# A change to a kernel

A Trainium2 kernel in Tile. Each change is traced through the code before it is run; then its result is given, and at the end why.

## The inputs

From the reference program:

~~~python
kernel_name = 'mk_adaln_d1_jaxref_r4_bd4b18'
~~~

The reference program's inputs, by name, type and shape:

~~~text
L0_attn_x: float32 [8, 1024, 256]
L0_attn_A: float32 [256, 256]
L0_attn_B: float32 [256, 256]
L0_attn_C: float32 [256, 256]
L0_attn_gamma: float32 [256]
L0_attn_beta: float32 [256]
L0_ffn_wf: float32 [256, 256]
L0_ffn_uf: float32 [256, 256]
L0_ffn_bf: float32 [256]
L0_ffn_wi: float32 [256, 256]
L0_ffn_ui: float32 [256, 256]
L0_ffn_bi: float32 [256]
L0_ffn_wc: float32 [256, 256]
L0_ffn_uc: float32 [256, 256]
L0_ffn_bc: float32 [256]
L0_ffn_wo: float32 [256, 256]
L0_ffn_uo: float32 [256, 256]
L0_ffn_bo: float32 [256]
L0_ffn_in_c: float32 [256]
L0_c: float32 [8, 256]
L0_wmod: float32 [256, 1536]
~~~

## The kernel

This version passes the check below. Parts that the changes do not touch are left out, as marked.

~~~python
from collections import deque
from contextlib import ExitStack
import concourse.bass as bass
import concourse.tile as tile
from concourse import mybir
from concourse.masks import make_identity
from concourse._compat import with_exitstack
F32 = mybir.dt.float32
I32 = mybir.dt.int32
AF = mybir.ActivationFunctionType
ALU = mybir.AluOpType
AX = mybir.AxisListType
PSUM = bass.MemoryType.PSUM
DRAM = bass.MemoryType.DRAM
P = 128
NB = 8
S = 1024
D = 256
KC = D // P
J = 16
L = S // J
WARM = 52
UNIT = 8
GROUP = 16
NGROUP = L // GROUP
TOL = 2.0 ** -20
EPS = 1e-5
IDLE = 3
FLOOR = 0.25
W32 = 32
Q = P // W32
@with_exitstack
def adaln_kernel(
    ctx: ExitStack,
    tc: tile.TileContext,
    x: bass.AP,
# ... lines 37 to 50 left out
    wo: bass.AP,
    uo: bass.AP,
    bo: bass.AP,
    in_c: bass.AP,
    c: bass.AP,
    wmod: bass.AP,
    out: bass.AP,
):
    nc = tc.nc
    ctx.enter_context(tc.manual_schedule())
    const = ctx.enter_context(tc.tile_pool(name="const", bufs=1))
    big = ctx.enter_context(tc.tile_pool(name="big", bufs=1))
    ld = ctx.enter_context(tc.tile_pool(name="ld", bufs=6))
    late = ctx.enter_context(tc.tile_pool(name="late", bufs=1))
    gates_p = ctx.enter_context(tc.tile_pool(name="gates_p", bufs=5))
    cpool = ctx.enter_context(tc.tile_pool(name="cpool", bufs=2))
    small = ctx.enter_context(tc.tile_pool(name="small", bufs=3))
    dram = ctx.enter_context(tc.tile_pool(name="dram", bufs=1, space=DRAM))
    psum = ctx.enter_context(tc.tile_pool(name="psum", bufs=1, space=PSUM))
    rings = {"rec": deque(["r0", "r1"]), "mm": deque(["m0", "m1", "m2"]), "gate": deque(["y0", "y1", "y2"])}
    def shaped(t, shape):
        n = 1
        for v in shape[1:]:
            n *= v
        t = t[: shape[0], :n]
        return t.rearrange("p (a b) -> p a b", a=shape[1]) if len(shape) == 3 else t
    def bank_at(place, shape, name):
        return shaped(psum.tile([P, 512], F32, tag=place, name=name), shape)
    def bank(shape, name, tag="mm"):
        ring = rings[tag]
        ring.rotate(-1)
        return bank_at(ring[-1], shape, name)
    def rec_bank(wide=False):
        return bank([P, KC, NB * J], "rec", "mm" if wide else "rec")
    def load_tile(name):
        return ld.tile([P, 2, D], F32, tag="ld", name=name)
    T = big.tile([P, KC, NB, L * J], F32, name="T")
    H = big.tile([P, KC, NB, L * J], F32, name="H")
    E = big.tile([P, KC, NB, J + 1], F32, name="E")
    def at_step(s):
        return slice(s * J, (s + 1) * J)
    idle = gates_p.tile([P, 2, D], F32, tag="gate", name="idle")
    nc.vector.memset(idle[:, 0, :], 0.0)
    idle_ps = bank([P, D], "idle_ps", "rec")
    def idle_mm():
        nc.tensor.matmul(idle_ps, idle[:, 0, :P], idle[:, 0, :], start=True, stop=True)
    for _ in range(IDLE):
        idle_mm()
    ident = const.tile([P, P], F32, name="ident")
    make_identity(nc, ident)
    mhalf = const.tile([P, 4], F32, name="mhalf")
    nc.gpsimd.memset(mhalf, -0.5)
    ones = const.tile([P, 1], F32, name="ones")
    nc.gpsimd.memset(ones, 1.0)
    nc.gpsimd.memset(E, 0.0)
    wT = {n: const.tile([P, KC, D], F32, name=f"{n}T") for n in
          ("A", "B", "C", "wf", "uf", "wi", "ui", "wc", "uc", "wo", "uo")}
    bias = {n: const.tile([P, KC], F32, name=f"{n}_col") for n in ("bf", "bi", "bc", "in_c")}
    first = {n: const.tile([P, KC], F32, name=f"{n}_first") for n in ("bf", "bi", "bc")}
    bo_bc = const.tile([P, D], F32, name="bo_bc")
    mods = const.tile([P, 4, NB], F32, name="mods")
    spare = const.tile([P, 6, 4, D], F32, name="spare")
    scT = const.tile([P, KC, NB], F32, name="scT")
    scR = const.tile([P, KC, P], F32, name="scR")
    rows = dram.tile([NB, 3, D], F32, name="rows")
    h1_rows = dram.tile([NB, S, D], F32, name="h1_rows")
    h2_rows = dram.tile([NGROUP * NB, Q, P, 2 * D // Q], F32, name="h2_rows")
    def unit_rows(t, b, u):
        rows = t[b].rearrange("(j s) d -> j s d", j=J)[:, u * UNIT : (u + 1) * UNIT]
        return rows if u >= 2 * (NGROUP - 1) else rows.rearrange("j s d -> s j d")
    def by_step(t):
        return t.rearrange("b (j s) d -> (b j) s d", j=J)
    def x_place(u):
        spots = {2: (0, 2), 3: (0, 3), 4: (1, 3)}
        if u == 0:
            return [gates_p.tile([P, 2, D], F32, tag="gate", name="x0") for _ in range(4)]
        if u == 1:
            return [cpool.tile([P, 2, D], F32, tag="c", name="x1") for _ in range(2)]
        if u in spots:
            k, pair = spots[u]
            t = H[:, k, :, pair * 2 * P : (pair + 1) * 2 * P]
        else:
            return [spare[:, 2 * (u - 5) + i] for i in range(2)]
        return [t[:, :4, :], t[:, 4:, :]]
    flat = spare[:, :3].rearrange("p u r d -> p (u r d)").rearrange("p (n m) -> p n m", m=P)
    sums = {n: flat[:, 4 * i : 4 * i + 4, :] for i, n in enumerate(("wi", "ui", "wc", "uc", "wf", "uf"))}
    h_sums = [spare[:, 3, 2 * i : 2 * i + 2, :].rearrange("p r (b m) -> p (r b) m", b=2) for i in range(2)]
    c_sums = spare[:, 4, 0:2, :].rearrange("p r (b m) -> p (r b) m", b=2)
    gb_rows = [spare[:, 4, 2 + i, :] for i in range(2)]
    ga_rows = [spare[:, 5, 2 * i : 2 * i + 2, :] for i in range(2)]
    def load_mod(col, queue):
        w = load_tile(f"wm_{col}")
        queue.dma_start(w, wmod[:, col * D : (col + 1) * D].rearrange("(k p) j -> p k j", p=P))
        return w
    def load_weight(src, name, queue):
        w = load_tile(f"{name}_nat")
        queue.dma_start(w, src.rearrange("(o p) i -> p o i", p=P))
        return w
    def silu_c():
        pair = load_tile("c_sb")
        c_sb, sig = pair[:NB, 0, :], pair[:NB, 1, :]
        nc.scalar.dma_start(c_sb, c)
        return c_sb, sig
    def silu_t(c_sb, sig):
        nc.scalar.activation(sig, c_sb, AF.Sigmoid)
        nc.vector.tensor_tensor(sig, c_sb, sig, ALU.mult)
        ps = bank([P, KC, NB], "scT_ps")
        for k in range(KC):
            nc.tensor.transpose(ps[:, k, :], sig[:, k * P : (k + 1) * P], ident[:NB, :NB])
        idle_mm()
        nc.vector.tensor_copy(
            scR.rearrange("p k (b j) -> p k b j", b=NB),
            ps.unsqueeze(3).to_broadcast([P, KC, NB, J]),
        )
        nc.scalar.copy(scT, ps)
    def mod_rows(w, i):
        ps = bank([P, D], f"row_ps_{i}", "gate")
        for k in range(KC):
            nc.tensor.matmul(ps, scR[:, k, :], w[:, k, :], start=(k == 0), stop=(k == KC - 1))
        if i == 0:
            nc.scalar.copy(row_mod[:, 0, :], ps)
        else:
            nc.scalar.add(row_mod[:, 1, :], ps, 1.0)
    def mod_cols(w, i, j0):
        ps = bank([P, 2, NB], f"mod_ps_{i}", "gate")
        for o in range(KC):
# ... lines 177 to 181 left out
            if o == KC - 1:
# ... lines 183 to 185 left out
                else:
                    nc.scalar.add(dst, ps, 1.0)
            yield 4
    def gate_rows(wa, wb, gm):
        ps = bank([NB, 2, D], "gate_ps", "rec")
        for g, w in enumerate((wa, wb)):
            for k in range(KC):
                nc.tensor.matmul(
                    ps[:, g, :], scT[:, k, :], w[:, k, :], start=(k == 0), stop=(k == KC - 1)
                )
        sgn, mag = load_tile("sgn")[:NB, :, :], load_tile("mag")[:NB, :, :]
        nc.vector.tensor_scalar(sgn, ps, 0.0, 2.0, ALU.is_ge, ALU.mult)
        nc.vector.tensor_scalar(sgn, sgn, -1.0, None, ALU.add)
# ... lines 199 to 207 left out
    def weight_sums(name):
        w, z = wT[name], sums[name]
        a11, a21, a12, a22 = (w[:, k, m * P : (m + 1) * P] for k in range(KC) for m in range(2))
        for dst, a, b, op in ((z[:, 0, :], a21, a22, ALU.add), (z[:, 1, :], z[:, 0, :], a11, ALU.subtract),
                              (z[:, 2, :], a11, a21, ALU.subtract), (z[:, 3, :], a12, z[:, 1, :], ALU.subtract)):
            nc.gpsimd.tensor_tensor(dst, a, b, op)
    def token_sums(engine, dst, v):
        engine.tensor_tensor(
            dst[:, 0:2, :], v[:, :, P:], v[:, 0, :].rearrange("p (n c) -> p n c", n=2), ALU.subtract
        )
        engine.tensor_tensor(dst[:, 2, :], v[:, 1, P:], dst[:, 0, :], ALU.subtract)
        engine.tensor_tensor(dst[:, 3, :], v[:, 1, :P], dst[:, 2, :], ALU.subtract)
    def transposed(name, w, tag, copy=None):
        ps = bank([P, KC, D], f"{name}_ps", tag)
        for k in range(KC):
            for o in range(KC):
                nc.tensor.transpose(
                    ps[:, k, o * P : (o + 1) * P], w[:, o, k * P : (k + 1) * P], ident
                )
            if k == KC - 1:
                (copy or nc.scalar.copy)(wT[name], ps)
            yield 2
    def whole(parts):
        for _ in parts:
            pass
# ... lines 233 to 247 left out
    def stats(dst, src, tag):
        st = small.tile([P, 6], F32, tag=f"st{tag}", name=f"st{tag}")
        nc.vector.bn_stats(st, src)
        nc.vector.bn_aggr(dst, st)
    def rstd_of(mv, n, tag):
        v = small.tile([P, n], F32, tag=f"v{tag}", name=f"v{tag}")
        nc.vector.tensor_scalar(v, mv[:, :, 1], EPS, None, ALU.add)
        r = small.tile([P, n], F32, tag=f"r{tag}", name=f"r{tag}", bufs=6)
        nc.gpsimd.tensor_tensor(r, v, mhalf[:, :n], ALU.pow)
        return r
    class FirstNorm:
        def __init__(self, keep=False):
            self.keep, self.tiles, self.ends, self.known, self.tp = keep, [], {}, {}, {}
        def load(self, s0, t):
            n = t.shape[1]
            nc.sync.dma_start(t, by_step(x)[:, s0 : s0 + n, :])
            self.tiles += [(s0 + q, t[:, q, :]) for q in range(n)]
            if self.keep:
                self.ends[s0 + n - 1] = (s0, t)
        def load_unit(self, u, parts=None):
            for i, t in enumerate(x_place(u)):
                if parts is None or i in parts:
                    self.load(u * UNIT + i * t.shape[1], t)
        def measure(self, i):
            if i >= len(self.tiles):
                return
            n = 2 if i < UNIT else 4
            if i % n == 0:
                self.mv = small.tile([P, 4, 2], F32, tag="mv1", name="mv1", bufs=6)[:, :n, :]
            stats(self.mv[:, i % n, :], self.tiles[i][1], "1")
            if i % n == n - 1:
                r = rstd_of(self.mv, n, "1")
                for q in range(n):
                    self.known[i - i % n + q] = (self.mv[:, q, 0:1], r[:, q : q + 1])
        def shift(self, i):
            if i >= len(self.tiles):
                return
            row, (m, r) = self.tiles[i][1], self.known.pop(i)
            nc.vector.scalar_tensor_tensor(
                row, row, m, row_mod[:, 1, :], ALU.subtract, ALU.mult
            )
            nc.vector.scalar_tensor_tensor(row, row, r, row_mod[:, 0, :], ALU.mult, ALU.add)
            if self.tiles[i][0] in self.ends:
                s0, t = self.ends[self.tiles[i][0]]
                nc.sync.dma_start(by_step(h1_rows)[:, s0 : s0 + t.shape[1], :], t)
        def turn(self, i):
            if i >= len(self.tiles):
                return
            tp = self.tp[i] = bank([P, KC, P], "tp1", "gate")
            for k in range(KC):
                nc.tensor.transpose(
                    tp[:, k, :], self.tiles[i][1][:, k * P : (k + 1) * P], ident
                )
        def place(self, i):
            if i in self.tp:
                nc.scalar.copy(T[:, :, :, at_step(self.tiles[i][0])], split(self.tp.pop(i)))
    def seed_b(s, wide=False):
        ps = rec_bank(wide)
        for k in range(KC):
            for m in range(KC):
                nc.tensor.matmul(
                    ps[:, m, :], wT["B"][:, k, m * P : (m + 1) * P], T[:, k, :, at_step(s)],
                    start=(k == 0 and m == 0), stop=False, skip_group_check=True,
                )
        return ps
    def seed_h(s):
        ps = rec_bank()
        nc.scalar.copy(split(ps), H[:, :, :, at_step(s)])
        return ps
    def split(ps):
        return ps.rearrange("p k (b j) -> p k b j", b=NB)
    def keep_b(ps, s):
        nc.scalar.copy(H[:, :, :, at_step(s)], split(ps))
    def add_a(ps, src):
        for k in range(KC):
            for m in range(KC):
                nc.tensor.matmul(
                    ps[:, m, :], wT["A"][:, k, m * P : (m + 1) * P], src[:, k, :, :],
                    start=False, stop=(k == KC - 1), skip_group_check=True,
                )
    starts, ends = E[:, :, :, 0:J], E[:, :, :, 1 : J + 1]
    class Sweep:
        def __init__(self, keep, direct=0):
            self.keep, self.direct, self.src, self.ps = keep, direct, starts, {}
            self.single = False
        def seed(self, s):
            if s < L and s not in self.ps:
                self.ps[s] = seed_b(s) if s < self.direct else seed_h(s)
        def step(self, s):
            ps = self.ps.pop(s)
            add_a(ps, self.src)
            if not self.single:
                self.seed(s + 1)
            if self.keep:
                dst = H[:, :, :, at_step(s)]
            elif s == L - 1:
                dst = ends
            else:
                dst = split(load_tile("h")[:, :, : NB * J])
            nc.scalar.activation(dst, split(ps), AF.Tanh)
            if self.single:
                self.seed(s + 1)
            self.src = dst
        def one_bank(self):
            self.single = True
            ring = rings["rec"]
            return ring.popleft()
    class Behind:
        def __init__(self):
            self.xt, self.py, self.r3, self.po, self.o = {}, {}, {}, {}, {}
            self.ct, self.ut, self.h1, self.turned, self.mv = {}, {}, {}, {}, {}
            self.act, self.half, self.gb, self.ga = {}, {}, {}, {}
            self.banks, self.late_act, self.y = {}, {}, {}
        def take_banks(self, other=None):
            self.other = other
            free = ["m0", "m1", "m2", other if other is not None else rings["rec"][-1]]
            self.banks = dict(zip(("py", "x2", "x1", "po"), free))
        def hand_back(self):
            return self.other
        def at(self, i):
            g, b = divmod(i, NB)
            return g, b, slice(g * 2 * P, (g + 1) * 2 * P)
        def load(self, i, halves=(0, 1), pool=None):
            g, b, _ = self.at(i)
            for name, to, src in (("xt", self.xt, x), ("h1", self.h1, h1_rows)):
                if i not in to:
                    if pool is None:
                        to[i] = load_tile(name)
                    else:
                        to[i] = pool.tile([P, 2, D], F32, tag="gate", name=name)
                for q in halves:
                    nc.sync.dma_start(to[i][:, q, :], unit_rows(src, b, 2 * g + q))
        def load_ga(self, i, place=None):
            g, b, _ = self.at(i)
            self.ga[i] = ga_rows[i % 2] if place is None else place
            nc.sync.dma_start(
                self.ga[i].rearrange("p a d -> p (a d)"),
                rows[b, 0:2, :].rearrange("a d -> (a d)").partition_broadcast(P),
            )
        def load_gb(self, i):
            g, b, _ = self.at(i)
            self.gb[i] = gb_rows[i % 2]
            nc.sync.dma_start(self.gb[i], rows[b, 2, :].partition_broadcast(P))
        def add_beta(self, i):
            g, b, _ = self.at(i)
            nc.gpsimd.tensor_tensor(
                self.xt[i], self.xt[i],
                self.ga[i][:, 1, :].unsqueeze(1).to_broadcast([P, 2, D]), ALU.add,
            )
        def reorder(self, i):
            g, b, cols = self.at(i)
            if g < NGROUP - 1:
                return
            for k in range(KC):
                nc.gpsimd.tensor_copy(
                    T[:, k, b, cols].rearrange("p (q j s) -> p q j s", q=2, j=J),
                    H[:, k, b, cols].rearrange("p (q s j) -> p q j s", q=2, j=J),
                )
        def project_seed(self, i):
            self.py[i, (0, 1)] = py = bank_at(self.banks["py"], [P, 2, D], "py")
            nc.scalar.copy(py, self.h1[i])
        def project(self, i, halves=(0, 1)):
            g, b, _ = self.at(i)
            h = T if g == NGROUP - 1 else H
            shape = [P, len(halves), D]
            seeded = (i, halves) in self.py
            if not seeded:
                self.py[i, halves] = (
                    bank_at(self.banks["py"], shape, "py") if self.banks else bank(shape, "py")
                )
            py = self.py[i, halves]
            for n, q in enumerate(halves):
                cq = slice((2 * g + q) * P, (2 * g + q + 1) * P)
                for k in range(KC):
                    nc.tensor.matmul(
                        py[:, n, :], h[:, k, b, cq], wT["C"][:, k, :],
                        start=(not seeded and n == 0 and k == 0), stop=(k == KC - 1),
                        skip_group_check=True,
                    )
                yield
            if not seeded:
                h1 = self.h1[i]
                nc.vector.tensor_tensor(
                    py, py, h1[:, halves[0] : halves[0] + len(halves), :], ALU.add
                )
        def norm_b(self, i, halves=(0, 1)):
            py, n = self.py.pop((i, halves)), len(halves)
            g, b, cols = self.at(i)
            mv = small.tile([P, 2, 2], F32, tag="mv2", name="mv2")[:, :n, :]
            for m in range(n):
                stats(mv[:, m, :], py[:, m, :], "2")
            self.half[i] = rstd_of(mv, n, "2")
            yield
            for m, q in enumerate(halves):
                nc.vector.scalar_tensor_tensor(
                    T[:, q, b, cols], py[:, m, :], mv[:, m, 0:1], self.ga[i][:, 0, :],
                    ALU.subtract, ALU.mult,
                )
        def norm_c(self, i, halves=(0, 1)):
            g, b, cols = self.at(i)
            n, xt, r = len(halves), self.xt[i], self.half.pop(i)
            places = [xt[:, q, :] if halves == (0,) else H[:, q, b, cols] for q in halves]
            for m, q in enumerate(halves):
                nc.vector.scalar_tensor_tensor(
                    places[m], T[:, q, b, cols], r[:, m : m + 1], xt[:, q, :], ALU.mult, ALU.add
                )
            yield
            mv3 = self.mv[i] = small.tile([P, 2, 2], F32, tag="mv3", name="mv3")[:, :n, :]
            for m, row in enumerate(places):
                stats(mv3[:, m, :], row, "3")
            self.half[i] = rstd_of(mv3, n, "3")
        def norm_d(self, i, halves=(0, 1)):
            n, mv3, r3 = len(halves), self.mv.pop(i), self.half.pop(i)
            nmr = small.tile([P, 2], F32, tag="nmr", name="nmr", bufs=6)[:, :n]
            nc.vector.scalar_tensor_tensor(nmr, mv3[:, :, 0], -1.0, r3, ALU.mult, ALU.mult)
            for m, q in enumerate(halves):
                self.r3[i, q] = (nmr[:, m : m + 1], r3[:, m : m + 1])
        def norms(self, i, halves=(0, 1)):
            whole(self.norm_b(i, halves))
            whole(self.norm_c(i, halves))
            self.norm_d(i, halves)
        def second_rows(self, i):
            g, b, cols = self.at(i)
            row = gates_p.tile([P, 2 * D], F32, tag="gate", name="row")
            for q in range(2):
                nmr, r3 = self.r3.pop((i, q))
                nc.scalar.activation(
                    row.rearrange("p (a q k f) -> p q k a f", a=Q, q=2, k=KC)[:, q],
                    H[:, q, b, cols].rearrange("p (k a f) -> p k a f", k=KC, a=Q),
                    AF.Identity, bias=nmr, scale=r3,
                )
            nc.sync.dma_start(
                h2_rows[i].rearrange("a p e -> p a e"), row.rearrange("p (a e) -> p a e", a=Q)
            )
        def near_rows(self, i):
            g, b, cols = self.at(i)
            for q in range(2):
                nmr, r3 = self.r3.pop((i, q))
                nc.scalar.activation(
                    T[:, q, b, cols], H[:, q, b, cols], AF.Identity, bias=nmr, scale=r3
                )
        def near(self, i):
            g, b, cols = self.at(i)
            tp = bank([P, KC, 2 * P], "tp2")
            for q in range(2):
                for k in range(KC):
                    nc.tensor.transpose(
                        tp[:, k, q * P : (q + 1) * P],
                        T[:, q, b, g * 2 * P + k * P : g * 2 * P + (k + 1) * P], ident,
                    )
            self.turned[i] = tp
            for k in range(KC):
                self.second(i, k)
        def second_back(self, i):
            g, b, cols = self.at(i)
            nc.sync.dma_start(
                T[:, :, b, cols],
                h2_rows[i].rearrange("a (m t) e -> (a m) (t e)", t=Q)
                .rearrange("p (c e) -> p c e", c=KC),
            )
        def second_turn(self, i, k):
            g, b, cols = self.at(i)
            if k == 0:
                self.turned[i] = gates_p.tile([P, KC, 2 * P], F32, tag="gate", name="turned")
            pieces = T[:, :, b, cols].rearrange("p c (t q k f) -> p k c t q f", t=2, q=2, k=KC)
            nc.vector.transpose(
                self.turned[i][:, k, :].rearrange("p (q m c t) -> p c t q m", q=2, m=W32, c=2),
                pieces[:, k],
            )
        def second(self, i, k):
            g, b, cols = self.at(i)
            nc.scalar.activation(
                T[:, k, b, cols], self.turned[i][:, k, :], AF.Identity,
                bias=mods[:, k, b : b + 1], scale=mods[:, 2 + k, b : b + 1],
            )
        def h_sum(self, i):
            g, b, cols = self.at(i)
            token_sums(nc.gpsimd, h_sums[i % 2], T[:, :, b, cols])
        names = (("wi", "ui", "bi", AF.Sigmoid), ("wc", "uc", "bc", AF.Tanh),
                 ("wf", "uf", "bf", AF.Sigmoid))
        def results(self, i):
            if i not in self.y:
                a, b, c = (bank_at(f"y{n}", [P, 2, 2 * P], f"y{n}") for n in range(3))
                self.y[i] = [(a[:, 0, :], b[:, 0, :]), (a[:, 1, :], b[:, 1, :]), (c[:, 0, :], c[:, 1, :])]
                self.whole_y = a, b, c
            return self.y[i]
        def gates_x(self, i, which):
            g, b, cols = self.at(i)
            y = self.results(i)
            for m in range(KC):
                for q in which:
                    for k in range(KC):
                        nc.tensor.matmul(
                            y[q][m], wT[self.names[q][0]][:, k, m * P : (m + 1) * P],
                            T[:, k, b, cols], start=(q == 0 or q == 2 and m == 0) and k == 0,
                            stop=(k == KC - 1), skip_group_check=True,
                        )
        M1, M2, M3, M4, M5, M6, M7 = (0, 0), (2, 2), (7, 3), (3, 7), (4, 4), (5, 6), (6, 5)
        def operand(self, i, state):
            g, b, cols = self.at(i)
            v = self.ct[g] if state else T[:, :, b, cols]
            z = c_sums if state else h_sums[i % 2]
            return [v[:, k, n * P : (n + 1) * P] for k in range(KC) for n in range(2)] + [
                z[:, n, :] for n in range(4)
            ]
        def product(self, i, n, state, which, dst, fresh=False):
            name = self.names[n][1 if state else 0]
            w, z = wT[name], sums[name]
            blocks = [w[:, k, m * P : (m + 1) * P] for k in range(KC) for m in range(2)] + [
                z[:, m, :] for m in range(4)
            ]
            nc.tensor.matmul(
                dst, blocks[which[0]], self.operand(i, state)[which[1]],
                start=fresh, stop=True, skip_group_check=True,
            )
        def gates(self, i):
# ... lines 564 to 571 left out
            ya, yb, yc = (t.rearrange("p n (r c) -> p n r c", r=2) for t in self.whole_y)
            def put(gates, state, which, place):
                for n in gates:
                    if place < 2:
                        dst = x_of[n][:, place, :]
                        self.product(i, n, state, which, dst, fresh=n // 2 not in begun)
                        begun.add(n // 2)
                    else:
                        m, half = divmod(place - 2, 2)
                        dst = y[n][m][:, half * P : (half + 1) * P]
                        self.product(i, n, state, which, dst)
            def both(gates, which, place):
                for state in parts:
                    put(gates, state, which, place)
            late_act = self.late_act[i] = gates_p.tile([P, KC, 2 * P], F32, tag="gate", name="act")
            kept = late_act.rearrange("p k (n c) -> p (k n) c", n=2)
            def views(gates, m, half):
                if len(gates) == 2:
                    return x2, (ya, yb)[m][:, :, half, :], kept[:, 0:2, :]
                return x1, yc[:, m : m + 1, half, :], kept[:, 2:3, :]
            def copy(gates, m):
                xs, block, twice = views(gates, m, 0)
                nc.scalar.copy(block, xs[:, :, 0, :])
                if m == 0:
                    nc.scalar.copy(twice, xs[:, :, 1, :])
            def add(gates, m):
                xs, block, twice = views(gates, m, 1)
                nc.vector.tensor_tensor(block, xs[:, :, 0, :], twice, ALU.add)
            for state in parts:
                for which, place in ((self.M1, 0), (self.M5, 1)):
                    for gates in (duo_, one):
                        put(gates, state, which, place)
            copy(duo_, 0)
            copy(one, 0)
# ... lines 606 to 609 left out
            yield "sums"
            add(duo_, 0)
            yield "sums"
            add(one, 0)
            both(duo_, self.M7, 0)
            both(one, self.M7, 0)
# ... lines 616 to 619 left out
            yield "last sums"
            add(duo_, 1)
            add(one, 1)
            yield "last"
            both(duo_, self.M4, 4)
            both(one, self.M3, 3)
            both(one, self.M4, 4)
        def gate_acts(self, i):
# ... lines 628 to 630 left out
            for n in range(3):
                if n == 2 and i in self.late_act:
                    act.append(self.late_act.pop(i))
                else:
                    act.append(gates_p.tile([P, KC, 2 * P], F32, tag="gate", name="act"))
# ... lines 636 to 643 left out
        def state(self, i):
            g, b, cols = self.at(i)
            ai, ag, af = self.act.pop(i)
            if b == 0:
                ct = self.ct[g] = cpool.tile([P, KC, 2 * P], F32, tag="c", name="ct")
                for m in range(KC):
                    nc.vector.scalar_tensor_tensor(
                        ct[:, m, :], af[:, m, :], bias["in_c"][:, m : m + 1], ai[:, m, :],
                        ALU.mult, ALU.add,
                    )
            else:
                ct = self.ct[g]
                nc.vector.tensor_tensor(af, af, ct, ALU.mult)
                nc.vector.tensor_tensor(ct, af, ai, ALU.add)
            if b < NB - 1:
                token_sums(nc.vector, c_sums, ct)
        def last_c(self, g, where):
            ct = self.ct.pop(g)
            pu = bank_at(where, [P, 2, D], "pu")
            for q in range(2):
                for k in range(KC):
                    nc.tensor.matmul(
                        pu[:, q, :], ct[:, k, q * P : (q + 1) * P], wT["uo"][:, k, :],
                        start=(q == 0 and k == 0), stop=(k == KC - 1), skip_group_check=True,
                    )
            ut = self.ut[g] = late.tile([P, 2, D], F32, tag="ut", name="ut")
            nc.vector.tensor_tensor(ut, pu, bo_bc.unsqueeze(1).to_broadcast([P, 2, D]), ALU.add)
        def out_mm(self, i, where=None, split=None):
            g, b, cols = self.at(i)
            po = self.po.setdefault(i, [])
            for q in range(2):
                cq = slice((2 * g + q) * P, (2 * g + q + 1) * P)
                if split is not None:
                    po.append(bank_at(split[q], [P, 2, D], "po"))
                elif where is not None:
                    po.append(po[0] if q else bank_at(where, [P, 2, D], "po"))
                for k in range(KC):
                    nc.tensor.matmul(
                        po[q][:, q, :], T[:, k, b, cq], wT["wo"][:, k, :],
                        start=(split is not None or where is not None) and k == 0,
                        stop=(k == KC - 1), skip_group_check=True,
                    )
                yield
        def out_seed(self, i):
            po = bank_at(self.banks["po"], [P, 2, D], "po")
            self.po[i] = [po, po]
            nc.scalar.copy(po, self.ut[i // NB])
        def out_tanh(self, i):
            o = self.o[i] = load_tile("o")
            nc.scalar.activation(o, self.po.pop(i)[0], AF.Tanh)
        def out_mul(self, i):
            o = self.o[i]
            row = self.gb.pop(i).unsqueeze(1).to_broadcast([P, 2, D])
            nc.vector.tensor_tensor(o, o, row, ALU.mult)
        def out_end(self, i):
            g, b, cols = self.at(i)
            nc.gpsimd.tensor_tensor(H[:, :, b, cols], H[:, :, b, cols], self.o.pop(i), ALU.add)
            for q in range(2):
                self.store(i, q, nc.sync)
        def store(self, i, q, queue):
            g, b, cols = self.at(i)
            queue.dma_start(unit_rows(out, b, 2 * g + q), H[:, q, b, cols])
        gb_all = T[:, 0, :, 0:D]
        def load_gb_all(self):
            for b in range(NB):
                nc.sync.dma_start(self.gb_all[:, b, :], rows[b, 2, :].partition_broadcast(P))
        def last_add(self, i, q=slice(0, 2)):
            part = self.po[i][q.start][:, q, :]
            nc.vector.tensor_tensor(part, part, self.ut[self.at(i)[0]][:, q, :], ALU.add)
            nc.scalar.activation(part, part, AF.Tanh)
        def last_mul(self, i):
            g, b, cols = self.at(i)
            po, row = self.po.pop(i), self.gb_all[:, b, :].unsqueeze(1)
            if i < NGROUP * NB - 1:
                o = load_tile("o")
                nc.vector.tensor_tensor(o, po[0], row.to_broadcast([P, 2, D]), ALU.mult)
                nc.gpsimd.tensor_tensor(H[:, :, b, cols], H[:, :, b, cols], o, ALU.add)
                self.store(i, 0, nc.sync)
                return
            halves = [(po[q][:, q, :], H[:, q, b, cols]) for q in range(2)]
            o = load_tile("o")
            nc.vector.tensor_tensor(o[:, 0, :], halves[0][0], row[:, 0, :], ALU.mult)
            nc.gpsimd.tensor_tensor(halves[0][1], halves[0][1], o[:, 0, :], ALU.add)
            self.store(i, 0, nc.sync)
            nc.vector.tensor_tensor(halves[1][0], halves[1][0], row[:, 0, :], ALU.mult)
            nc.vector.tensor_tensor(halves[1][1], halves[1][1], halves[1][0], ALU.add)
            self.store(i, 1, nc.scalar)
        def finish(self, i0, ready):
            n = NGROUP * NB
            b = self.banks
            places = deque([rings["rec"][0], b["py"]] + ["y0", "y1", "y2"] + [b["po"]])
            for i in range(i0 + 1, n - 1):
                whole(self.out_mm(i, places.popleft()))
            for i in range(i0, n + 1):
# ... lines 738 to 748 left out
                if i == n - 1:
                    self.last_add(i, slice(1, 2))
                    self.store(i - 2, 1, nc.scalar)
                    self.store(i - 1, 1, nc.sync)
        def run(self, sweep=None, make=None, compare=None, ready=lambda: None):
            n = NGROUP * NB
            lag = 3
            steps = deque(range(GROUP, L)) if sweep is not None else ()
            checks = []
            def step():
                if steps:
                    s = steps.popleft()
                    sweep.step(s)
                    if s == L - 1:
                        checks.append(compare())
            def have(i):
                return 0 <= i < n
            def whole_norms(i):
                whole(self.project(i, (1,)))
                g, b, cols = self.at(i)
                nc.gpsimd.tensor_copy(H[:, 0, b, cols], self.xt[i][:, 0, :])
                self.norms(i, (1,))
            def fill():
                for i in range(2):
                    step()
                    whole_norms(i)
                self.load(3)
                step()
                make(8)
                step()
                self.near_rows(0)
                make(8)
                step()
                self.near(0)
                whole(self.project(2))
                self.norms(2)
                self.load_ga(3)
                make(99)
                weight_sums("uf")
                self.gates_x(0, (0,))
                step()
                self.near_rows(1)
                self.gates_x(0, (1,))
                step()
                self.near(1)
                self.gates_x(0, (2,))
                self.add_beta(3)
                self.h_sum(1)
                step()
            def steps_of(t):
                if t < NB + lag:
                    return 3
                return 3 if t % NB == lag else 1
            if sweep is None:
                self.take_banks()
                self.load_ga(0)
                self.load(0)
                self.add_beta(0)
            else:
                fill()
                late_w = [(nm, load_weight(w, nm, nc.sync)) for nm, w in (("wo", wo), ("uo", uo))]
                self.take_banks(sweep.one_bank())
                rings["late"] = deque([self.banks["x2"], self.banks["x1"]])
            for t in range(0 if sweep is None else lag, n + lag):
                j, o = t - lag, t - lag - NB
                later, cur, far, turn = (have(i) for i in (t + 1, t, t - 1, t - 2))
                norm, first_slot = far, sweep is not None and t == lag
                if first_slot:
                    norm = turn = False
                if sweep is None and j == 0:
                    self.gates_x(0, (0, 1, 2))
                gates = self.gates(j) if j > 0 else iter(())
                project = self.project(t) if cur else iter(())
                places = {0: "", 1: "a", 2: "ad", 3: "abd", 4: "abcd"}[steps_of(t) if steps else 0]
                norm_b = self.norm_b(t - 1) if norm else iter(())
                norm_c = self.norm_c(t - 1) if norm else iter(())
                def step_at(place):
                    if place in places:
                        step()
                if later:
                    self.load(t + 1)
                outs = iter(())
                if have(o):
                    self.load_gb(o)
                    self.out_seed(o)
                    outs = self.out_mm(o)
                if t == 3 * NB:
                    self.load_gb_all()
                if j == 0:
                    self.gate_acts(j)
                    self.state(j)
                next(gates, None)
                if first_slot:
                    for nm, w in late_w:
                        whole(transposed(nm, w, "late"))
                        next(project)
                        step_at("ab"[nm == "uo"])
                elif j == 0:
                    pass
                else:
                    step_at("a")
                if not places:
                    next(outs, None)
                next(norm_b, None)
                next(norm_b, None)
                if cur and (t > lag or sweep is None and t > 0):
                    self.project_seed(t)
                if later:
                    self.load_ga(t + 1)
                if have(o - 1):
                    self.out_mul(o - 1)
                    self.out_end(o - 1)
                next(gates, None)
                if j % NB == 0:
                    if j > 0:
                        step_at("b")
                    next(gates, None)
                next(norm_c, None)
                if later:
                    self.add_beta(t + 1)
                    self.reorder(t + 1)
                if j % NB != 0:
                    next(gates, None)
                if turn:
                    self.second_turn(t - 2, 0)
                next(gates, None)
                if turn:
                    self.second_turn(t - 2, 1)
                    for k in range(KC):
                        self.second(t - 2, k)
                    self.h_sum(t - 2)
                next(gates, None)
                next(norm_c, None)
                if norm:
# ... lines 883 to 895 left out
                if far:
                    self.second_rows(t - 1)
                    self.second_back(t - 1)
                if have(o):
                    self.out_tanh(o)
                step_at("d")
                if j == n - 1:
                    whole(self.out_mm(o + 1, self.banks["x2"]))
                if have(j) and j % NB == NB - 1:
                    self.last_c(j // NB, self.banks["x1"] if j == n - 1 else self.banks["po"])
                if j == n - 1:
# ... lines 907 to 911 left out
    xs = [gates_p.tile([P, 2, D], F32, tag="gate", name="xs") for _ in range(2)]
    wm = {1: load_mod(1, nc.sync), 0: load_mod(0, nc.scalar)}
    norm.load(L - WARM, xs[0])
    nat = {"B": load_weight(B, "B", nc.sync)}
    norm.load(L - WARM + 2, xs[1])
    nat["A"] = load_weight(A, "A", nc.sync)
    nat["C"] = load_weight(C, "C", nc.sync)
    for half, more in enumerate(((("wi", wi), ("wc", wc)), (("wf", wf), ("ui", ui), ("uc", uc)))):
        norm.load_unit(2, (half,))
        for n, w in more:
            nat[n] = load_weight(w, n, nc.sync)
    for u in range(3, UNIT):
        norm.load_unit(u)
    silu_t(c_sb, sig)
    row_mod = late.tile([P, 2, D], F32, tag="ut", name="row_mod")
    def between(*names):
        for n in names:
            whole(transposed(n, nat[n], "rec"))
# ... lines 930 to 935 left out
    for i in range(2):
        norm.shift(i)
        norm.turn(i)
        if i == 0:
            between("C")
        norm.place(i)
    def gate_tables():
        wa, wb = load_mod(2, nc.sync), load_mod(5, nc.sync)
        gm = load_tile("gm")[:NB, :, :]
        nc.sync.dma_start(gm[:, 0, :], gamma.partition_broadcast(NB))
        nc.sync.dma_start(gm[:, 1, :], beta.partition_broadcast(NB))
        nc.sync.dma_start(bo_bc, bo.partition_broadcast(P))
        for n, v in (("bf", bf), ("bi", bi), ("bc", bc), ("in_c", in_c)):
            nc.sync.dma_start(bias[n], v.rearrange("(k p) -> p k", p=P))
        yield
        yield
        for _ in gate_rows(wa, wb, gm):
            yield
    def weights():
        todo = [("uf", uf), (3, None), (4, None), (None, None)]
        ahead = deque()
        def fetch():
            while todo and len(ahead) < 4:
                n, w = todo.pop(0)
                if n is None:
                    ahead.append((n, None))
                elif w is None:
                    ahead.append((n, load_mod(n, nc.sync)))
                else:
                    ahead.append((n, load_weight(w, n, nc.sync)))
        fetch()
        yield 0
        while ahead:
            n, w = ahead.popleft()
            if n is None:
                parts = first_bias()
            elif n in (3, 4):
# ... lines 973 to 977 left out
    def make(records):
        while records > 0:
            n = next(made, None)
            if n is None:
                return
            records -= n
    tables, made = gate_tables(), weights()
    def ahead(i):
        norm.shift(i + 4)
        norm.measure(i + 8)
    ps = {}
    for i in range(2):
# ... lines 990 to 994 left out
        if i == 1:
            norm.place(2)
        keep_b(ps[s], s)
        between(*(("wi", "wc"), ("wf", "ui", "uc"))[i])
# ... lines 999 to 1004 left out
    for s in range(L - WARM, L):
# ... lines 1006 to 1014 left out
        norm.turn(m + 3)
        norm.place(m + 3)
        ahead(m)
        if s + 2 < L:
# ... lines 1019 to 1024 left out
    for _ in tables:
        pass
    behind = Behind()
    for s in range(GROUP):
        sweep.step(s)
        norm.turn(WARM + 3 + s)
        norm.place(WARM + 3 + s)
        ahead(WARM + s)
        if s == 0:
            next(made)
        if s == 6:
            for i in range(3):
                behind.load_ga(i, spare[:, 3, 0:2, :] if i == 2 else None)
        if 1 <= s <= 5:
            weight_sums(("wi", "ui", "wc", "uc", "wf")[s - 1])
        if s == 5:
            for i in range(2):
                behind.load(i, (0,), gates_p)
        if s == UNIT:
            for i in range(2):
                behind.load(i, (1,))
            behind.add_beta(0)
            behind.load(2)
        if s in (10, 12):
            i = (s - 10) // 2
            whole(behind.project(i, (0,)))
            behind.norms(i, (0,))
            behind.add_beta(i + 1)
        elif s > 10:
            make(8 if s > 11 else 4)
    flag = const.tile([1, 1], I32, name="flag")
    def compare():
        diff, near = load_tile("diff"), load_tile("near")
        diff, near = (
            t.rearrange("p k d -> p (k d)")[:, : KC * NB * J].rearrange("p (a j) -> p a j", j=J)
            for t in (diff, near)
        )
        nc.vector.tensor_tensor(
            diff, H[:, :, :, at_step(L - 1)].rearrange("p k b j -> p (k b) j"),
            E[:, :, :, 1:].rearrange("p k b j -> p (k b) j"), ALU.subtract,
        )
        nc.vector.tensor_scalar(near, diff, TOL, None, ALU.is_le)
        nc.vector.scalar_tensor_tensor(near, diff, -TOL, near, ALU.is_ge, ALU.mult)
        count = small.tile([P, 1], F32, tag="count", name="count")
        nc.vector.tensor_reduce(count, near, AX.XY, ALU.add)
        yield
        total = bank_at(behind.banks["x1"], [1, 1], "total")
        nc.tensor.matmul(total, count, ones, start=True, stop=True)
        nc.vector.tensor_scalar(flag, total, float(P * KC * NB * J), None, ALU.not_equal)
    again = []
    def ready():
        again.append(nc.values_load(flag[0:1, 0:1], min_val=0, max_val=1))
        engines = [mybir.EngineType[n] for n in ("PE", "Activation", "DVE", "Pool", "SP")]
        tc.mark_branch_hint_location("again", "LikelyTaken", engines)
    behind.run(sweep, make, compare, ready)
    rings["rec"].append(behind.hand_back())
    with tc.If(again[0] == 0, preferred_fallthrough_block=False, label="again") as once:
        pass
    with once.Else():
        row_mod = late.tile([P, 2, D], F32, tag="ut", name="row_mod")
        for i in range(2):
            mod_rows(load_mod(i, nc.sync), i)
        for u in range(L // UNIT):
            redo = FirstNorm()
            for q in range(0, UNIT, 2):
                redo.load(u * UNIT + q, load_tile("xs"))
            for i in range(UNIT):
                redo.measure(i)
            for i in range(UNIT):
                redo.shift(i)
                redo.turn(i)
                redo.place(i)
            for s in range(u * UNIT, (u + 1) * UNIT):
                keep_b(seed_b(s), s)
# ... lines 1099 to 1105 left out
_INS = ['L0_attn_x', 'L0_attn_A', 'L0_attn_B', 'L0_attn_C', 'L0_attn_gamma', 'L0_attn_beta',
# ... lines 1107 to 1109 left out
_OUTS = [((NB, S, D), 'float32')]
def kernel(**inputs):
# ... lines 1112 to 1118 left out
    for name in _INS:
        a = _np.ascontiguousarray(inputs[name])
        arrays[f"in_{name}_dram"] = a
        args.append(nc.dram_tensor(f"in_{name}_dram", a.shape, _mybir.dt.from_np(a.dtype), kind="ExternalInput").ap())
    for i, (shape, dtype) in enumerate(_OUTS):
        dt = _mybir.dt.from_np(_np.dtype(dtype))
        args.append(nc.dram_tensor(f"out_{i}_dram", shape, dt, kind="ExternalOutput").ap())
# ... lines 1126 to 1131 left out
~~~

## The check

Each version is built for the chip and then run in the instruction-level simulator with its race detector on. The run must end, and the outputs must be finite and agree with the reference within bounds. A version can fail by a data race, a semaphore race, a deadlock, NaN or inf, wrong values, a read of memory that it has not written, or a refusal by the build. The simulator fills memory that was never written with NaN and refuses most reads of bytes that still belong to an earlier tile. Tile gives a tile its slot at its first write; tiles of one tag take their slots in the order in which the code first writes them, while other ready work may be reordered; a deadlock over slots is found when the kernel is built. The race detector takes semaphore waits and drains, with what follows from them, as order. Queue order serves between TensorE's matmuls and transposes, except in the row-tile case below; on another engine it does not order a compute instruction's write after an earlier compute instruction's read, whatever the distance. It also counts as data races, when nothing orders them, two engines on one PSUM bank and 32-partition quadrant, reads included; two matmuls from different row tiles of one tiling mode into one bank and quadrant; and two Pool instructions in which different Q7 cores both read or both write the same 16 partitions, the cores being counted from each operand's start partition. A wait on an engine's compute instruction covers its earlier compute instructions. Most reads of SBUF or PSUM bytes last written under another tensor's name are refused, padding included.

## Change 1, to the kernel above

~~~diff
--- before.py
+++ after.py
@@ -60,7 +60,7 @@
     ctx.enter_context(tc.manual_schedule())
     const = ctx.enter_context(tc.tile_pool(name="const", bufs=1))
     big = ctx.enter_context(tc.tile_pool(name="big", bufs=1))
-    ld = ctx.enter_context(tc.tile_pool(name="ld", bufs=6))
+    ld = ctx.enter_context(tc.tile_pool(name="ld", bufs=1))
     late = ctx.enter_context(tc.tile_pool(name="late", bufs=1))
     gates_p = ctx.enter_context(tc.tile_pool(name="gates_p", bufs=5))
     cpool = ctx.enter_context(tc.tile_pool(name="cpool", bufs=2))
@@ -82,8 +82,12 @@
         return bank_at(ring[-1], shape, name)
     def rec_bank(wide=False):
         return bank([P, KC, NB * J], "rec", "mm" if wide else "rec")
-    def load_tile(name):
-        return ld.tile([P, 2, D], F32, tag="ld", name=name)
+    places_ld, tag_of = {"ld": deque(range(6))}, {"xt": 0, "h1": 1}
+    def load_tile(name, ring="ld"):
+        r = places_ld.get(ring, places_ld["ld"])
+        r.rotate(-1)
+        tag_of[name] = r[-1]
+        return ld.tile([P, 2, D], F32, tag=f"ld{r[-1]}", name=name)
     T = big.tile([P, KC, NB, L * J], F32, name="T")
     H = big.tile([P, KC, NB, L * J], F32, name="H")
     E = big.tile([P, KC, NB, J + 1], F32, name="E")
@@ -359,6 +363,9 @@
             self.act, self.half, self.gb, self.ga = {}, {}, {}, {}
             self.banks, self.late_act, self.y = {}, {}, {}
         def take_banks(self, other=None):
+            a, b = tag_of["xt"], tag_of["h1"]
+            rest = [t for t in places_ld["ld"] if t not in (a, b)]
+            places_ld.update(xt=deque([*rest[:2], a]), h1=deque([rest[2], b]), o=deque(rest[3:]))
             self.other = other
             free = ["m0", "m1", "m2", other if other is not None else rings["rec"][-1]]
             self.banks = dict(zip(("py", "x2", "x1", "po"), free))
@@ -372,18 +379,15 @@
             for name, to, src in (("xt", self.xt, x), ("h1", self.h1, h1_rows)):
                 if i not in to:
                     if pool is None:
-                        to[i] = load_tile(name)
+                        to[i] = load_tile(name, name)
                     else:
                         to[i] = pool.tile([P, 2, D], F32, tag="gate", name=name)
                 for q in halves:
                     nc.sync.dma_start(to[i][:, q, :], unit_rows(src, b, 2 * g + q))
-        def load_ga(self, i, place=None):
+        def load_ga(self, i, what, place=None):
             g, b, _ = self.at(i)
-            self.ga[i] = ga_rows[i % 2] if place is None else place
-            nc.sync.dma_start(
-                self.ga[i].rearrange("p a d -> p (a d)"),
-                rows[b, 0:2, :].rearrange("a d -> (a d)").partition_broadcast(P),
-            )
+            row = self.ga[i, what] = ga_rows[i % 2][:, what, :] if place is None else place[:, what, :]
+            nc.sync.dma_start(row, rows[b, what, :].partition_broadcast(P))
         def load_gb(self, i):
             g, b, _ = self.at(i)
             self.gb[i] = gb_rows[i % 2]
@@ -392,7 +396,7 @@
             g, b, _ = self.at(i)
             nc.gpsimd.tensor_tensor(
                 self.xt[i], self.xt[i],
-                self.ga[i][:, 1, :].unsqueeze(1).to_broadcast([P, 2, D]), ALU.add,
+                self.ga[i, 1].unsqueeze(1).to_broadcast([P, 2, D]), ALU.add,
             )
         def reorder(self, i):
             g, b, cols = self.at(i)
@@ -440,7 +444,7 @@
             yield
             for m, q in enumerate(halves):
                 nc.vector.scalar_tensor_tensor(
-                    T[:, q, b, cols], py[:, m, :], mv[:, m, 0:1], self.ga[i][:, 0, :],
+                    T[:, q, b, cols], py[:, m, :], mv[:, m, 0:1], self.ga[i, 0],
                     ALU.subtract, ALU.mult,
                 )
         def norm_c(self, i, halves=(0, 1)):
@@ -689,7 +693,7 @@
             self.po[i] = [po, po]
             nc.scalar.copy(po, self.ut[i // NB])
         def out_tanh(self, i):
-            o = self.o[i] = load_tile("o")
+            o = self.o[i] = load_tile("o", "o")
             nc.scalar.activation(o, self.po.pop(i)[0], AF.Tanh)
         def out_mul(self, i):
             o = self.o[i]
@@ -782,7 +786,8 @@
                 self.near(0)
                 whole(self.project(2))
                 self.norms(2)
-                self.load_ga(3)
+                self.load_ga(3, 1)
+                self.load_ga(3, 0)
                 make(99)
                 weight_sums("uf")
                 self.gates_x(0, (0,))
@@ -801,8 +806,10 @@
                 return 3 if t % NB == lag else 1
             if sweep is None:
                 self.take_banks()
-                self.load_ga(0)
-                self.load(0)
+                for i in range(2):
+                    self.load_ga(i, 1)
+                    self.load(i)
+                self.load_ga(0, 0)
                 self.add_beta(0)
             else:
                 fill()
@@ -825,7 +832,8 @@
                 def step_at(place):
                     if place in places:
                         step()
-                if later:
+                if first_slot:
+                    self.load_ga(t + 1, 1)
                     self.load(t + 1)
                 outs = iter(())
                 if have(o):
@@ -854,7 +862,7 @@
                 if cur and (t > lag or sweep is None and t > 0):
                     self.project_seed(t)
                 if later:
-                    self.load_ga(t + 1)
+                    self.load_ga(t + 1, 0)
                 if have(o - 1):
                     self.out_mul(o - 1)
                     self.out_end(o - 1)
@@ -867,6 +875,9 @@
                 if later:
                     self.add_beta(t + 1)
                     self.reorder(t + 1)
+                if have(t + 2):
+                    self.load_ga(t + 2, 1)
+                    self.load(t + 2)
                 if j % NB != 0:
                     next(gates, None)
                 if turn:
@@ -1034,7 +1045,8 @@
             next(made)
         if s == 6:
             for i in range(3):
-                behind.load_ga(i, spare[:, 3, 0:2, :] if i == 2 else None)
+                for what in (1, 0):
+                    behind.load_ga(i, what, spare[:, 3, 0:2, :] if i == 2 else None)
         if 1 <= s <= 5:
             weight_sums(("wi", "ui", "wc", "uc", "wf")[s - 1])
         if s == 5:
@@ -1054,7 +1066,7 @@
             make(8 if s > 11 else 4)
     flag = const.tile([1, 1], I32, name="flag")
     def compare():
-        diff, near = load_tile("diff"), load_tile("near")
+        diff, near = load_tile("diff", "h1"), load_tile("near", "h1")
         diff, near = (
             t.rearrange("p k d -> p (k d)")[:, : KC * NB * J].rearrange("p (a j) -> p a j", j=J)
             for t in (diff, near)
@@ -1078,6 +1090,7 @@
         tc.mark_branch_hint_location("again", "LikelyTaken", engines)
     behind.run(sweep, make, compare, ready)
     rings["rec"].append(behind.hand_back())
+    places_ld["ld"] = deque(range(6))
     with tc.If(again[0] == 0, preferred_fallthrough_block=False, label="again") as once:
         pass
     with once.Else():
~~~

### Trace

1. The hunks, in order.
- Pool `ld` goes from `bufs=6` on one tag to `bufs=1`, with tags `ld0`..`ld5` picked by `load_tile` through rings, and with `tag_of`.
- `take_banks` splits the six tags: three for `xt`, two for `h1`, one for `o`.
- `load` and `out_tanh` name their ring. `load_ga` loads one row (`what`) at a time, and `add_beta` and `norm_b` read `ga[i, 1]` and `ga[i, 0]`.
- `fill` and the `sweep is None` start change their calls. The loop loads t+1 only in the first slot, and t+2 after `add_beta(t+1)`.
- The s==6 calls are split. `compare` takes `diff` and `near` from ring `h1`. The `ld` ring is reset before the `If`.

2. Tags at `take_banks`. The printed loads after `behind.load(2)` (xt2, h1_2) are xt3, h1_3, wo and uo; `first_bias` is unseen. The ring, oldest first, is then [xt2, h1_2, a, b, wo, uo]. So xt gets [xt2's, h1_2's, a], h1 gets [wo's, b] and o gets [uo's]. The space is six tiles of 4 KiB, as before.

3. Does `load(4)` at t=3 destroy `wo`? xt4 takes xt2's tag, and `norms(2)` has already read xt2. h1_4 takes wo's tag, while `whole(transposed(nm, w, "late"))` reads wo later in the code. Tile makes the DMA on `nc.sync` wait for that release. The transposes need only wo's own DMA, which was issued earlier on the same queue. Nothing ahead of them on PE needs a later sync DMA, so this is a delay and not a cycle.

4. h1_5, also loaded at t=3, takes b, the tag of h1_3. `project(3)` is unseeded and reads h1_3 in its closing vector add, after the load in code if that add lies in the hidden tail. That add needs two matmul groups already traced by `next(project)`, and no later DMA. The wait can be met.

5. Steady state, t=12. `load(14)`: xt14 takes xt11's tag, and the first `next(norm_c)` has already read xt11. h1_14 takes h1_12's tag, which `project_seed(12)` read before that. For `o`, `out_mul` and `out_end` of o-1 precede `out_tanh`, so one tag serves. At the end, t=n-3 loads n-1 and `have(t + 2)` stops further loads.

6. Beta and alpha rows. `load_ga(t+2, 1)` writes the beta row of parity t, last read by `add_beta(t)` one iteration before. `load_ga(t+1, 0)` writes the alpha row last read by the second `next(norm_b)` for t-1, just above it. At t=3, `load_ga(4,1)` and `load_ga(4,0)` fill both rows before their reads. i=2 uses `spare[:, 3, 0:2, :]` for both rows, as before. In the second run, (0,1), (1,1) and (0,0) come before the loop and (1,0) in it. All rows are written.

7. When does `compare` run? Steps 16..63 are 48, and `fill` takes 8 of them. Slots t=3..10 take 24, t=11 takes 3, t=12..18 take 7, t=19 takes 3, and t=20, 21, 22 take one each: 40. So s=63 is issued at t=22 in `step_at("a")`, and `checks.append(compare())` only makes the generator. Its body is advanced in lines left out.

8. Can those lines run it only at the very end, with no h1 tile alive? The body reads `H[:, :, :, at_step(L - 1)]`. These columns belong to group 3, and `norm_c(24)` overwrites them for b=0 at t=25. For the passing version to compare the right data, the first part has to be traced by t=24. The hidden places inside the loop body for those t are lines 883 to 895, after `self.load(t + 2)`. The exact slot is unseen.

9. Take t=22 at that place. The two h1 tags hold h1_23 (loaded at t=21) and h1_24 (just loaded). h1_23 is read by `project_seed(23)` at t=23, and h1_24 by `project_seed(24)` at t=24. `load_tile("diff", "h1")` rotates to the older tag, h1_23's, and `near` to h1_24's. So the vector write of `diff` must wait for ACT's `nc.scalar.copy(py, self.h1[i])` with i=23. The old pool of six gave `diff` and `near` slots apart from the unread h1 tiles.

10. What does `project_seed(23)` wait for? It writes the tile of `self.banks["py"]`, one bank, whose previous tile is py(22). py(22) is read by `norm_b(22)` on the vector engine (`stats` and `scalar_tensor_tensor`), issued at t=23, so after `diff` in the code. The Trainium skill's page on the tensor engine gives VectorE a strict FIFO. In code order the chain closes: `diff` waits for seed 23, seed 23 waits for `norm_b(22)`, and `norm_b(22)` stands behind `diff` on the vector queue. `near` repeats the trouble with seed 24 and `norm_b(23)`. At t=23 or t=24 the same chain holds with shifted indices.

11. Can the order be relaxed? Data alone has no cycle: if `norm_b(22)` moved ahead of `diff`, the seed would run and free the tag. But the kernel enters `tc.manual_schedule()`, which suggests that each engine keeps the code's order. Step 3's wait was harmless because it crossed queues; here both ends sit on the vector queue. Whether the builder would hoist is not shown by any printed line.

12. The rest, briefly. `last_mul` uses ring `ld` by default once the xt and h1 loads are over, so its tags come free in turn. In a sweep with `keep` false, `load_tile("h")` now waits for one fixed tag instead of any free one. Gate tables hold `wa`, `wb` and `gm` across yields, so a similar wait is possible there, but some of the lines are left out. In the redo, `tag_of` still names two distinct tags and the reset ring has all six.

13. Weighing. Rows, tags and operands in the steady loop close. The one access that does not is `diff` and `near` on the two h1 tags while h1(t+1) and h1(t+2) are unread; it forms a cycle through the py bank on the in-order vector queue. A slot deadlock found at the build is forecast. What remains for a pass is a scheduler that hoists `norm_b`.

Verdict before the run: it deadlocks (chance of passing: 27 in 100).

### Result

The version deadlocked.

~~~text
DeadlockException: Deadlock detected!
Tile diff_4907 (needed by I-4909, InstTensorTensor from kernel.py::1074) is waiting for a slot of tag 'ld4' of pool 'ld' (bufs=1); all of that tag's slots are held by h1_4685.
Tile py_4961 (needed by I-4962, InstTensorCopy from kernel.py::412) is waiting for a slot of tag 'm0' of pool 'psum' (bufs=1); all of that tag's slots are held by py_4810.
If the tiles on a line above must be live at the same time, raise bufs= for their tag or give some of them another tag.
  line 1139, in kernel: with _tile.TileContext(nc) as tc:
~~~

## Trying a fix

Steps 9 and 10 found it: diff_4907 needs tag 'ld4', held by unread h1_4685, whose reader writes py_4961 on 'm0', held by py_4810. `load_tile("diff", "h1")` set it off. The repair gives both compare operands finished T columns, free wherever the left-out lines run `compare`.

~~~diff
--- before.py
+++ after.py
@@ -1067,8 +1067,6 @@
     flag = const.tile([1, 1], I32, name="flag")
     def compare():
-        diff, near = load_tile("diff", "h1"), load_tile("near", "h1")
         diff, near = (
-            t.rearrange("p k d -> p (k d)")[:, : KC * NB * J].rearrange("p (a j) -> p a j", j=J)
-            for t in (diff, near)
+            T[:, 1, b, : KC * NB * J].rearrange("p (a j) -> p a j", j=J) for b in range(2)
         )
         nc.vector.tensor_tensor(
~~~

`diff` and `near` need no slot. They cover 256 columns of `T[:, 1, b]` for b=0 and b=1, last read by `out_mm` at t=11 and t=12; `gb_all` uses only plane 0, and the redo rewrites T. The h1 ring then turns only for loads. The risks are a left-out reader of those columns and a later slot deadlock in `finish` or the second run; both look smaller than the closed fault. Chance of passing: 80 in 100.

The patched version passed the check.

The pass confirms that moving `diff` and `near` off the h1 tags removes the slot deadlock and that no later one appears; the patched version was not run on a chip. It cures the fault and gives up only the change's placing of the two operands in ring `h1`. The order that it adds is that of the T columns: their new writes come after the `out_mm` reads of t=11 and t=12, and the redo's writes come after the comparison. The run does not prove each hunk alone, nor where the left-out lines advance `compare`.

## Why change 1 failed

The deciding rule is in the message: with one slot per tag, a new tile waits until that tag's holder is released. The borrowed ring has two tags, and from `self.load(t + 2)` until the next `project_seed` both hold rows not yet read. The message does not print the last link, `norm_b` behind the comparison on the vector queue; `tc.manual_schedule()` makes it likely. Before the change, six slots under one tag and loads of only t+1 protected these lines.

On a chip. The build stops while the instructions are being ordered, so no program exists and nothing reaches a chip.

The trace in hindsight. The forecast was right. Steps 9 and 10 decided it, and the count of step 7 holds. One figure is false: step 2 gives the `ld` tiles 4 KiB, but `[P, 2, D]` in F32 is 2 x 256 x 4 bytes, or 2 KiB per partition. The space is still six such tiles as before, so nothing in the forecast rests on it.

Steps 7 and 8 rest on left-out lines for the slot where `compare` is advanced and for the remaining `step_at` calls. Step 11 left the builder's freedom to reorder open; the deadlock shows that no reordering saved the build. Its reason for step 3 is wrong: a wait is not harmless because it crosses queues, and the failing chain itself goes from the vector queue to ACT and back. Step 3's wait can be met because the transposes that read `wo` need nothing that stands behind the waiting DMA. The first-slot waits of steps 3 and 4 and the possible gate-table wait of step 12 did not stop the patched version, which passed with the same lines.

To carry over. When a shared pool is split into single-slot tags and loads are moved a trip earlier, list for each borrowed tag the unread tile that holds it, and follow that tile's reader through its own bank wait back to the queue of the borrower.
